# A change to a kernel

A Trainium2 kernel in raw Bass. Each change is traced through the code before it is run; then its result is given, and at the end why.

## The inputs

From the reference program:

~~~python
kernel_name = 'mk_flamingo_gated_d4_seqx_r8_5f686c'
~~~

The reference program's inputs, by name, type and shape:

~~~text
x: float32 [8, 128, 512]
ctx_4096: float32 [8, 128, 512]
mask_BxSxS2_bk0: bool [8, 128, 128]
g_xattn: float32 [4]
g_ffn: float32 [4]
L0_xattn_position_bias: float32 [32, 128, 128]
L0_xattn_ln_weight: float32 [512]
L0_xattn_w_q: float32 [4096, 512]
L0_xattn_w_k: float32 [4096, 512]
L0_xattn_w_v: float32 [4096, 512]
L0_xattn_w_out: float32 [512, 4096]
L0_ffn_W_base: float32 [512, 512]
L0_ffn_b_base: float32 [512]
L0_ffn_W_router: float32 [8, 512]
L0_ffn_A_stack: float32 [8, 16, 512]
L0_ffn_B_stack: float32 [8, 512, 16]
L1_xattn_Wq: float32 [1536, 512]
L1_xattn_Wk: float32 [384, 512]
L1_xattn_Wv: float32 [384, 512]
L1_xattn_Wo: float32 [512, 1536]
L1_ffn_W_base: float32 [512, 512]
L1_ffn_b_base: float32 [512]
L1_ffn_W_gate: float32 [8, 512]
L1_ffn_A: float32 [8, 16, 512]
L1_ffn_B: float32 [8, 512, 16]
L2_xattn_Wq: float32 [512, 512]
L2_xattn_bq: float32 [512]
L2_xattn_Wk: float32 [512, 512]
L2_xattn_bk: float32 [512]
L2_ffn_weight_q: int32 [512, 512]
L2_ffn_scale: float32 [512, 8]
L2_ffn_zp: float32 [512, 8]
L2_ffn_bias: float32 [512]
L3_xattn_Wq: float32 [512, 512]
L3_xattn_bq: float32 [512]
L3_xattn_Wk: float32 [512, 128]
L3_xattn_bk: float32 [128]
L3_xattn_Wv: float32 [512, 128]
L3_xattn_bv: float32 [128]
L3_xattn_Wo: float32 [512, 512]
L3_xattn_bo: float32 [512]
L3_ffn_w_gate: float32 [256, 512]
L3_ffn_s_wgate: float32 [256]
L3_ffn_w_up: float32 [256, 512]
L3_ffn_s_wup: float32 [256]
L3_ffn_w_down: float32 [512, 256]
L3_ffn_s_wdown: float32 [512]
L3_ffn_inv_gate: float32 [512]
L3_ffn_inv_up: float32 [512]
L3_ffn_inv_inter: float32 [256]
~~~

## The kernel

This version passes the check below. Parts that the changes do not touch are left out, as marked.

~~~python
from contextlib import ExitStack
from collections import namedtuple
import concourse.bass as bass
from concourse import mybir
F32 = mybir.dt.float32
F32R = mybir.dt.float32r
BF16 = mybir.dt.bfloat16
U8 = mybir.dt.uint8
U32 = mybir.dt.uint32
I32 = mybir.dt.int32
ALU = mybir.AluOpType
ACT = mybir.ActivationFunctionType
AX_X = mybir.AxisListType.X
P = 128
NB = 8
D = 512
DC = D // P
# ... lines 18 to 23 left out
NHP = H0 // 2
NE, RANK = 8, 16
# ... lines 26 to 34 left out
U3 = 2 * G3
QMAX = 127.0
ROUND = 12582912.0
SWIGLU_LIMIT = 10.0
# ... lines 39 to 45 stand in the diff
STEP_UNITS, STEP_COPIES = K_UNITS + Q_UNITS, K_UNITS + 1
UNITS_0, COPIES_0 = STEP_UNITS + V_UNITS, STEP_COPIES + V_UNITS
UNITS_2, COPIES_2 = 2 * STEP_UNITS + V_UNITS, 2 * STEP_COPIES + V_UNITS
UNITS_ALL = UNITS_0 + (NHP - 1) * STEP_UNITS + (NHP // 2 - 1) * V_UNITS
# ... lines 50 to 62 left out
def steps(eng, body):
    body(step_at(0))
    with eng.Fori(0, NHP // 2 - 2) as it:
        body(Step(2 * it + 1, 1, it + 1, UNITS_0 + STEP_UNITS + UNITS_2 * it, COPIES_0 + STEP_COPIES + COPIES_2 * it))
        body(Step(2 * it + 2, 0, it + 2, UNITS_0 + UNITS_2 + UNITS_2 * it, COPIES_0 + COPIES_2 + COPIES_2 * it))
    for p in range(NHP - 3, NHP):
        body(step_at(p))
PASSES = ((0, 0), (0, 1), (1, 0))
C_PARTS = [(c, slice(h * HT, (h + 1) * HT)) for c in range(2) for h in range(2)] + [(c, slice(0, NB * P)) for c in (2, 3)]
X_ORDER = [b for k in range(NPAIR) for b in (k, k + NPAIR)]
def build(nc, A, out):
    with ExitStack() as ctx:
        sems = {}
        def S(name):
            if name not in sems:
                sems[name] = ctx.enter_context(nc.semaphore(name))
            return sems[name]
        def sb(stack, name, shape, dt=F32):
            return stack.enter_context(nc.sbuf_tensor(name, shape, dt))
        banks2 = [ctx.enter_context(nc.psum_tensor(f"banks{k}", [P, 2, 512], F32)) for k in range(4)]
        def bank(n):
            return banks2[n // 2][:, n % 2, :]
        x_res = sb(ctx, "x_res", [P, NB, D])
        ident = sb(ctx, "ident", [P, P])
        iota8 = sb(ctx, "iota8", [P, NE])
# ... lines 88 to 94 left out
        ctx_a = ExitStack()
        ctx_w = ExitStack()
        c_raw = sb(ctx_w, "c_raw", [P, DC, NB * P])
        ctx_w.close()
# ... lines 99 to 102 left out
        ctx_w = ExitStack()
        stage_o = sb(ctx_w, "stage_o", [P, 7, 2, P])
        ctx_w.close()
        for m in "okqv":
            ctx_w = ExitStack()
            w_raw[m] = sb(ctx_w, f"w_raw_{m}", [P, w_cols[m]])
            ctx_w.close()
            if m == "v":
                ctx_w = ExitStack()
                x_raw = sb(ctx_w, "x_raw", [P, NB, D])
                ctx_w.close()
            if m == "q":
                ctx_w = ExitStack()
                s_last = sb(ctx_w, "s_last", [P, 2, 4, P])
                at_last = [sb(ctx_w, f"at_last{l}", [P, 2, HT], F32R) for l in range(2)]
                ctx_w.close()
            low = sb(ctx_a, f"w_{m}1", [P, w_cols[m]], F32R)
            w_part[m] = [sb(ctx_a, f"w_{m}0", [P, w_cols[m]], F32R), low]
        ctx_w = ExitStack()
        stage_q = sb(ctx_w, "stage_q", [P, 7, 2, P])
        ctx_w.close()
# ... lines 124 to 126 left out
        ctx_w = ExitStack()
        stage_a = sb(ctx_w, "stage_a", [P, 7, 2, P])
        diag = sb(ctx_w, "diag", [P, NB, P])
        ctx_w.close()
# ... lines 131 to 145 left out
        s_at = lambda p, g: (s_last if is_step(p, NHP - 1) and g >= 2 else sA)[:, g % 2]
        at_at = lambda l, p, g: (at_last if is_step(p, NHP - 1) and g < 2 else atT)[l][:, g % 2, :]
# ... lines 148 to 150 left out
        xrs = sb(ctx_a, "xrs", [P, 2, NB])
        ctx_a.close()
        ctx_b = ExitStack()
# ... lines 154 to 160 stand in the diff
        ctx_g = ExitStack()
        cT_lo = sb(ctx_g, "cT_part1", [P, DC, PT2], F32R)
        ctx_g.close()
        v1_lo1 = sb(ctx_f, "v1_part1_1", [P, 2, KV1 * HD1], F32R)
        sb(ctx_f, "cT_lo_rest", [P, DC * PT2 - 2 * KV1 * HD1])
        sb(ctx_f, "f0_rest", [P, 32])
# ... lines 167 to 172 stand in the diff
        sb(ctx_f, "f1_rest", [P, 32])
        ctx_f.close()
        xh = sb(ctx_b, "xh", [P, 2, D], BF16)
# ... lines 176 to 180 left out
        ctx_g = ExitStack()
        tb = {"f0": sb(ctx_g, "tb_f0", [P, D])}
        ctx_g.close()
        k1_lo[2] = sb(ctx_b, "k1_part1_2", [HD1, 2, 2 * P], F32R)
        tb.update({k: sb(ctx_b, "tb_" + k, [P, D]) for k in ("f1", "f2", "x3")})
        ctx_g = ExitStack()
        xn = sb(ctx_g, "xn", [P, 2, D])
        ctx_g.close()
        pT1_lo = sb(ctx_b, "pT1_part1", [P, 2, G1 * P], F32R)
        ctx_g = ExitStack()
        xnT = sb(ctx_g, "xnT", [P, DC, PT2])
        xb = sb(ctx_g, "xb", [P, 2, D])
        ctx_g.close()
        ctx_g = ExitStack()
        cTpp = [sb(ctx_g, "cT_part0", [P, DC, PT2], F32R), cT_lo]
        ctx_g.close()
        v1_lo = [sb(ctx_b, "v1_part1_0", [P, 2, KV1 * HD1], F32R), v1_lo1]
        sb(ctx_b, "cT_rest", [P, DC * PT2 - 2 * KV1 * HD1])
        pT1 = sb(ctx_b, "pT1", [P, 2, G1 * P], F32R)
        cTp = sb(ctx_b, "cTp", [P, DC, PT2])
        lg = sb(ctx_b, "lg", [P, 2, NE])
# ... lines 202 to 206 left out
        oh = sb(ctx_b, "oh", [P, 2, 3, NE])
        ctx_g = ExitStack()
        hs = sb(ctx_g, "hs", [P, 2, P])
        hsT = sb(ctx_g, "hsT", [P, 2, P])
        ctx_g.close()
# ... lines 212 to 215 left out
        ctx_1 = ExitStack()
        in_place, raw1 = {}, {}
        for n, cols in (("wq1", H1 * HD1), ("wk1", KV1 * HD1), ("wv1", KV1 * HD1)):
            high_1 = sb(ctx_1, n + "_0", [P, DC, cols], F32R)
            ctx_x = ExitStack()
            raw1[n] = sb(ctx_x, n + "_raw", [P, DC, cols])
            ctx_x.close()
            in_place[n] = [high_1, sb(ctx_1, n + "_1", [P, DC, cols], F32R)]
# ... lines 224 to 229 stand in the diff
            wo1_raw.append(sb(ctx_x, f"wo1_raw_{k}", [P, NCH, D]))
            ctx_x.close()
            wo1.append([high_1, sb(ctx_1, f"wo1_1_{k}", [P, NCH, D], F32R)])
        q1 = sb(ctx_1, "q1", [HD1, 2, G1, PT2], F32R)
        at1_hi = sb(ctx_1, "at1_0", [P, 2 * NCH, PT2], F32R)
        ctx_x = ExitStack()
        at1_raw = sb(ctx_x, "at1_raw", [P, 2 * NCH, PT2])
        ctx_x.close()
# ... lines 238 to 241 left out
        ctx_1.close()
        ctx_2 = ExitStack()
# ... lines 244 to 250 left out
        ctx_g = ExitStack()
        f1p = [sb(ctx_g, f"f1base_{l}", [P, DC, D], F32R) for l in range(2)]
        ctx_g.close()
        ctx_g = ExitStack()
        wg3 = sb(ctx_g, "wg3", [P, DC, 2 * I3])
        wd3 = sb(ctx_g, "wd3", [P, IC3, D])
        ctx_g.close()
# ... lines 258 to 263 left out
        ctx_p = ExitStack()
# ... lines 265 to 270 left out
        zp2 = sb(ctx_p, "zp2", [P, DC, D])
        ctx_x = ExitStack()
        raw2 = {m: sb(ctx_x, f"w{m}2_raw", [P, DC, D]) for m in "kq"}
        ctx_x.close()
        w2 = [sb(ctx_p, f"w2_{l}", [P, DC, D], F32R) for l in range(2)]
# ... lines 276 to 280 left out
        ctx_p.close()
        ctx_p = ExitStack()
# ... lines 283 to 303 left out
        ctx_p.close()
        ctx_2.close()
        ctx_b.close()
# ... lines 307 to 318 left out
        def pairs_split(eng, body, third, fourth, end):
            with eng.Fori(0, NPAIR - 2) as i:
                body(i, False)
            third()
            body(NPAIR - 2, False)
            fourth()
            body(NPAIR - 1, True)
            end()
        nothing = lambda: None
# ... lines 328 to 331 left out
        def _(sp):
            def load(slot, source):
                sp.dma_start(w_raw[slot][:, 0:source.shape[1]], source).then_inc(S(f"w{slot}_ld"), 16)
            def load_bias(n, par):
                if not (isinstance(n, int) and n < 2):
                    sp.wait_ge(S("s_added"), 4 * (n - 1))
# ... lines 338 to 352 left out
            for k, g in enumerate(("g_xattn", "g_ffn")):
# ... lines 354 to 364 left out
            def head_pair(s):
                p, par, turn, units, _ = s
                if is_step(p, NHP - 1):
                    return
                if par == 0:
                    sp.wait_ge(S("pj"), units)
                    if is_step(p, NHP - 2):
# ... lines 372 to 378 left out
                if is_step(p, NHP - 2):
                    load("k", A["w0o"][NHP - 1])
# ... lines 381 to 387 left out
            def load_ffn(f):
                w = ffn[f]
                sp.dma_start(w["ra"][:, :, 0:NE], A[f + "r"]).then_inc(S("ffn_ld"), 16)
                sp.dma_start(w["ra"][:, :, NE:], A[f + "a"]).then_inc(S("ffn_ld"), 16)
                sp.dma_start(w["base"][:], A[f + "base"]).then_inc(S("ffn_ld"), 16)
# ... lines 393 to 398 stand in the diff
            load_ctx(0)
            sp.wait_ge(S("res"), NB)
            sp.dma_start(wq1_raw[:], A["wq1"]).then_inc(S("wq1_ld"), 16)
            for t, n in ((wk1_raw, "wk1"), (wv1_raw, "wv1")):
                sp.dma_start(t[:], A[n]).then_inc(S("wkv1_ld"), 16)
            def out_weights(n, kv):
# ... lines 405 to 415 stand in the diff
                    if i + 1 < NPAIR or kv < KV1:
                        sp.wait_ge(S("x1_out"), 6 * i + used)
                        out_weights(KV1 * i + kv, kv % KV1)
                if i + 2 < NPAIR:
                    next_ctx(i + 2, i + 2)
            sp.wait_ge(S("x1_s"), NB * KV1)
            load_ffn("f1")
            sp.wait_ge(S("res"), NB * (L1X + 1))
# ... lines 424 to 430 left out
            for c in range(DC):
                for h in range(2):
                    g = 2 * c + h
                    for t, n in ((sc2, "sc2"), (zp2, "zp2")):
# ... lines 435 to 439 left out
            def next_ctk(i):
                sp.wait_ge(S("res"), NB * L2X + 2 * i)
# ... lines 442 to 462 left out
        def _(pool):
            pool.memset(neg_half[:], -0.5)
            pool.memset(ident[:], 0.0)
            pool.iota(iota8[:], pattern=[[1, NE]], base=0, channel_multiplier=0, allow_small_or_imprecise_dtypes=True)
            pool.drain()
            pool.affine_select(out=ident[:], in_=ident[:], compare_op=ALU.not_equal, fill=1.0, base=0,
                               pattern=[[-1, P]], channel_multiplier=1).then_inc(S("const_ready"), 1)
            def split(slot, n):
                pool.wait_ge(S(f"w{slot}_hi"), n + PARTS_0[slot])
                pool.tensor_tensor(w_part[slot][1][:], w_raw[slot][:], w_part[slot][0][:].bitcast(F32),
                                   ALU.subtract).then_inc(S(f"w{slot}_lo"), 1)
            for c in range(DC):
                t = slice(c * 2 * P, (c + 1) * 2 * P)
                pool.wait_ge(S("wk_hi"), min(c, 2) + 1)
                pool.tensor_tensor(w_part["k"][1][:, t], w_raw["k"][:, t], w_part["k"][0][:, t].bitcast(F32),
                                   ALU.subtract).then_inc(S("wk_lo"), 1)
            def first_values(c):
                v = V_PARTS[c]
                pool.wait_ge(S("wv_hi"), c + 1)
                pool.tensor_tensor(w_part["v"][1][:, v], w_raw["v"][:, v], w_part["v"][0][:, v].bitcast(F32),
                                   ALU.subtract).then_inc(S("wv_lo"), 1)
# ... lines 484 to 491 left out
            def head_pair(s):
                p, par, turn, _, _ = s
                if is_step(p, NHP - 1):
# ... lines 495 to 498 left out
                if par == 0 and not is_step(p, NHP - 2):
# ... lines 500 to 502 left out
                pool.wait_ge(S("var_ready"), n + 1)
                pool.tensor_tensor(rstd[:, 0:2], ve[:, 0:2], neg_half[:, 0:2], ALU.pow).then_inc(S("rstd_ready"), 1)
            def add_bias(L, i, t, js=(0, 1)):
# ... lines 506 to 511 stand in the diff
                def body(i, last):
                    add_bias(L, i, t)
                    if L != L2F:
# ... lines 515 to 518 left out
            def rest(parts, raw, name, n=1, c0=0, c1=DC):
                pool.wait_ge(S(name + "_hi"), n)
                for c in range(c0, c1):
                    e = pool.tensor_tensor(parts[1][:, c, :], raw[:, c, :], parts[0][:, c, :].bitcast(F32), ALU.subtract)
                if c1 == DC:
                    e.then_inc(S(name + "_lo"), 1)
            def context_rest(n):
                rest(cTpp, cTp, "cT", n + 1)
                pool.drain().then_inc(S("cT_used"), 1)
            def queries_rest(kv):
                k = slice(NCH * P * kv, NCH * P * (kv + 1))
                pool.wait_ge(S("w1_hi"), kv + 1)
                pool.tensor_tensor(wq1[1][:, :, k], wq1_raw[:, :, k], wq1[0][:, :, k].bitcast(F32), ALU.subtract)\
                    .then_inc(S("w1_lo"), 1)
            def x1_first():
                pool.wait_ge(S("xn_ready"), NB * (L0F - 1) + NB)
                queries_rest(0)
            def x1_end():
                pool.wait_ge(S("wkv1_lo"), 2)
                queries_rest(1)
                pool.wait_ge(S("ffn_out"), NB)
# ... lines 540 to 542 left out
            pairs_split(pool, ffn_pool(L0F, tb["f0"]), nothing, x1_first, x1_end)
            def out_rest(i, kv):
                for c in range(NCH):
                    pool.wait_ge(S("w1_hi"), KV1 + NCH * (KV1 * i + kv) + (max(c, 1) if kv == KV1 - 1 else c) + 1)
                    pool.tensor_tensor(wo1[kv % 2][1][:, c, :], wo1_raw[kv % 2][:, c, :],
                                       wo1[kv % 2][0][:, c, :].bitcast(F32), ALU.subtract).then_inc(S("w1_lo"), 1)
            def split_attended(i, kv, b):
                k, t = slice(NCH * (kv % 2), NCH * (kv % 2) + NCH), slice(b * P, (b + 1) * P)
                pool.wait_ge(S("x1_ah"), 4 * (KV1 * i + kv) + 3 + b)
                pool.tensor_tensor(at1[1][:, k, t], at1_raw[:, k, t], at1[0][:, k, t].bitcast(F32),
                                   ALU.subtract).then_inc(S("x1_at"), 1)
            def x1_pool(i, last):
                rsqrt(NPAIR * (L1X - 1) + i + 1)
# ... lines 556 to 561 left out
                        out_rest(i, 3)
                    if kv + 1 < KV1:
                        for b in range(2):
                            split_attended(i, kv, b)
# ... lines 566 to 577 stand in the diff
                context_rest(NPAIR)
            def x2_weights():
                pool.wait_ge(S("xn_ready"), NB * (L1F - 1) + NB)
                rest(wq2, raw2["q"], "wq2")
            pairs_split(pool, ffn_pool(L1F, tb["f1"]), nothing, x2_weights, x2_end)
            rsqrt(NPAIR * (L2X - 1) + 1)
            context_rest(NPAIR + 1)
            def x2_pool(i, last):
                if not last:
# ... lines 587 to 593 stand in the diff
            pool.memset(vbd[:], 0.0)
            pool.drain()
            pool.affine_select(out=kmask[:], in_=kmask[:], compare_op=ALU.is_ge, fill=0.0, base=0,
                               pattern=[[-HALF3, 2], [-HD3, KV3 // 2]], channel_multiplier=1)
            pool.drain()
            pool.affine_select(out=kmask[:], in_=kmask[:], compare_op=ALU.is_ge, fill=0.0, base=HD3 - 1,
# ... lines 600 to 602 left out
            pairs_ahead(pool, ffn_pool(L2F, tb["f2"]))
# ... lines 604 to 617 left out
            for U, i, u in units3:
# ... lines 619 to 635 left out
                if i == 0 and 2 <= u < 2 + DC + IC3:
# ... lines 637 to 639 left out
                    if c < DC:
                        e = pool.tensor_tensor(wg3[:, c, :], wg3[:, c, :], sgu3[:].rearrange("p w n -> p (w n)"), ALU.mult)
                    else:
# ... lines 643 to 649 stand in the diff
            f3_rsqrt(NPAIR - 1)
            for j in range(2):
                for w in range(2):
                    f3_smooth(NPAIR - 1, j, w)
        @block.scalar
        def _(act):
            def context_chunk(c, t=slice(0, NB * P), part=""):
                act.wait_ge(S(f"c{c}{part}_loaded"), 16)
                act.activation(cT[0][:, c, t], c_raw[:, c, t], ACT.Copy).then_inc(S("c_hi"), 1)
            def round_w(slot, n):
                act.wait_ge(S(f"w{slot}_ld"), 16 * (n + 1))
                act.activation(w_part[slot][0][:], w_raw[slot][:], ACT.Copy).then_inc(S(f"w{slot}_hi"), 1)
            def round_part(slot, t):
                act.activation(w_part[slot][0][:, t], w_raw[slot][:, t], ACT.Copy).then_inc(S(f"w{slot}_hi"), 1)
            def store_half(dst, src, done):
                act.wait_ge(S("pj"), done)
                act.activation(dst, src, ACT.Copy).then_inc(S("pj_out"), 1)
# ... lines 667 to 670 left out
            def round_q(n):
                act.wait_ge(S("q_sum"), n + 1)
                act.activation(w_part["q"][0][:], w_raw["q"][:], ACT.Copy).then_inc(S("wq_hi"), 1)
# ... lines 674 to 690 left out
            def rows_high(k):
                t = slice(k * P, (k + 1) * P)
                if k == NPAIR - 1:
                    act.wait_ge(S("xw_ready"), 3 * k + 2)
                    act.activation(xT[0][:, 0:2, :, t], stage[k][:, 0:2], ACT.Copy).then_inc(S("x_prep"), 1)
                    act.wait_ge(S("xw_ready"), 3 * k + 3)
                    act.activation(xT[0][:, 2:, :, t], stage[k][:, 2:], ACT.Copy).then_inc(S("x_prep"), 1)
                    return
                act.wait_ge(S("xw_ready"), 3 * k + 3)
                act.activation(xT[0][:, :, :, t], stage[k][:], ACT.Copy).then_inc(S("x_prep"), 1)
            def diagonal(k):
                for j, b in enumerate((k, k + NPAIR)):
                    e = act.activation(diag[:, b, :], ident[:], ACT.Copy, scale=xrs[:, 1, 2 * k + j:2 * k + j + 1])
# ... lines 704 to 729 left out
            def store_pT(p, g):
                act.wait_ge(S("tp"), 4 * p + g + 1)
                act.activation(pTA[:, g % 2, :], bank(4), ACT.Copy).then_inc(S("pT_ready"), 1)
            def store_at(p, g):
                act.wait_ge(S("pv"), 4 * p + g + 1)
                act.activation(at_at(0, p, g), bank(5), ACT.Copy).then_inc(S("at_hi"), 1)
            def head_pair(s):
                p, par, turn, units, _ = s
                last = is_step(p, NHP - 1)
# ... lines 739 to 744 left out
                if last:
                    store_pT(p, 0)
                    exps(p, 2)
                    store_at(p, 0)
# ... lines 749 to 754 stand in the diff
                    store_at(p, 3)
                    return
                keys(0)
# ... lines 758 to 770 left out
                if par == 0 and not is_step(p, NHP - 2):
# ... lines 772 to 780 left out
            def store_xnT(L, i, js=(0, 1), banks=(0, 1)):
                for j in js:
                    act.wait_ge(S("tr"), NB * (L - 1) + 2 * i + j + 1)
                    src, t = bank(banks[j]).rearrange("p (c t) -> p c t", c=DC), slice(j * P, (j + 1) * P)
                    if L in WHOLE:
                        act.activation(xnT[:, :, t], src, ACT.Copy).then_inc(S("xnT_ready"), 1)
                    if L in PARTS:
                        act.activation(xnTp[0][:, :, t], src, ACT.Copy).then_inc(S("xnT_hi"), 1)
            def high(part, raw, name):
                act.activation(part[:], raw, ACT.Copy).then_inc(S(name + "_hi"), 1)
# ... lines 791 to 795 left out
            def ffn_act(L):
                second = int(L == L1F)
                def body(i, last):
                    for j in range(2):
                        act.wait_ge(S("ffn_top"), NB * second + 2 * i + j + 1)
                        act.activation(e2[:, j, :], m8[:, j, 0:1], ACT.Exp, bias=m8[:, j, 1:2], scale=-1.0)\
                           .then_inc(S("ffn_e2"), 1)
                    for j in range(2):
                        act.wait_ge(S("ffn_hst"), NB * second + 2 * i + j + 1)
                        act.activation(hsT[:, j, :], bank(2 + j)[:, 256:256 + P], ACT.Copy).then_inc(S("ffn_hsT"), 1)
                    store_next(L, i, last)
                return body
            def x1_act(i, last):
                for c in range(NCH):
                    act.wait_ge(S("k1_mm"), NCH * i + c + 1)
                    src = bank(2 + c).rearrange("p (s b t) -> p b s t", s=2, b=2)
                    act.activation(k1[:, c].rearrange("p b (s t) -> p b s t", s=2), src[0:HD1], ACT.Copy)
                    act.activation(k1[c * BLK:(c + 1) * BLK, G1 - 1].rearrange("p b (s t) -> p b s t", s=2), src[HD1:P],
                                   ACT.Copy).then_inc(S("k1_ready"), 1)
                def queries(kv, c0, c1):
                    act.wait_ge(S("q1_mm"), 8 * i + 2 * kv + c0 // 2 + 1)
                    src = bank(6 + c0 // 2).rearrange("p (c t) -> p c t", c=2)
                    act.activation(q1[:, kv % 2, c0:c1, :], src[0:HD1, 0:c1 - c0], ACT.Copy, scale=float(HD1) ** -0.5)
                    for c in range(c0, c1):
                        e = act.activation(q1[c * BLK:(c + 1) * BLK, kv % 2, G1 - 1, :], src[HD1:P, c - c0], ACT.Copy,
# ... lines 821 to 830 left out
                def probsT(kv, b):
                    for t in range(2):
                        act.wait_ge(S("x1_tp"), 2 * (8 * i + 2 * kv + b) + t + 1)
                        act.activation(pT1[:, t, :], bank(t), ACT.Copy).then_inc(S("x1_pT_hi"), 1)
                def out_high(kv, c0=0, c1=NCH):
                    if c0 == 0:
                        act.wait_ge(S("wo1_ld"), 16 * (KV1 * i + kv + 1))
                    for c in range(c0, c1):
                        act.activation(wo1[kv % 2][0][:, c, :], wo1_raw[kv % 2][:, c, :], ACT.Copy)\
# ... lines 840 to 844 left out
                def attended(kv, b, heads=True, rest=True):
                    src, t = bank(2 + 2 * b).rearrange("p (h t) -> p h t", h=G1), slice(b * P, (b + 1) * P)
                    c0 = NCH * (kv % 2)
                    if heads:
                        act.wait_ge(S("x1_pv"), 8 * i + 2 * kv + b + 1)
                        act.activation(at1_raw[0:HD1, c0:c0 + NCH, t], src[0:HD1, 0:NCH], ACT.Copy)
                    if rest:
                        for c in range(NCH):
                            e = act.activation(at1_raw[HD1:P, c0 + c, t], src[c * BLK:(c + 1) * BLK, G1 - 1], ACT.Copy)
                        e.then_inc(S("x1_ah"), 1)
                def attended_high(kv, b):
                    k, t = slice(NCH * (kv % 2), NCH * (kv % 2) + NCH), slice(b * P, (b + 1) * P)
                    act.activation(at1[0][:, k, t], at1_raw[:, k, t], ACT.Copy).then_inc(S("x1_ah"), 1)
# ... lines 858 to 887 left out
                else:
                    act.wait_ge(S("ffn_ld"), 128)
# ... lines 890 to 902 left out
            def x2_act(i, last):
# ... lines 904 to 908 left out
                for j in range(2):
                    act.wait_ge(S("x2_tp"), 2 * i + j + 1)
                    act.activation(pT2[:, j, :], bank(2 + j)[:, 0:P], ACT.Copy).then_inc(S("x2_pT"), 1)
# ... lines 912 to 954 left out
            def f3_input(i):
                for j in range(2):
                    for w in range(2):
                        act.wait_ge(S("f3_tr"), 4 * i + 2 * j + w + 1)
                        act.activation(qTs[:, w, :, j * P:(j + 1) * P], bank(2 * j + w).rearrange("p (c t) -> p c t", c=DC),
                                       ACT.Copy, bias=-ROUND).then_inc(S("f3_qT"), 1)
# ... lines 961 to 971 left out
            def x1_queries(kv):
                k = slice(NCH * P * kv, NCH * P * (kv + 1))
                act.activation(wq1[0][:, :, k], wq1_raw[:, :, k], ACT.Copy).then_inc(S("w1_hi"), 1)
# ... lines 975 to 1028 left out
        def _(pe):
# ... lines 1030 to 1096 left out
            def out_product(p, b, dst, start=True, stop=True):
                w = wo_final if is_step(p, NHP - 1) else wo_
                if b == 0:
                    pe.wait_ge(S("at_lo"), 4 * p + 3)
                    if is_step(p, NHP - 1):
                        pe.wait_ge(S("wk_lo"), NHP + DC)
# ... lines 1103 to 1113 left out
            def head_pair(s):
# ... lines 1115 to 1167 left out
                if last:
# ... lines 1169 to 1175 left out
                    pe.wait_ge(S("s_added"), 4 * p + 1)
                    scores(2)
                    begin(5, 1)
                    pe.wait_ge(S("s_added"), 4 * p + 2)
# ... lines 1180 to 1187 left out
                    pe.wait_ge(S("s_added"), 4 * p + 4)
# ... lines 1189 to 1196 left out
                    for b, dst in enumerate((0, 1, 6, 7)):
# ... lines 1198 to 1244 left out
            def wait_parts(L, i, j):
                pe.wait_ge(S("xnT_lo"), NB * PARTS[L] + 2 * i + j + 1)
            def split_product(dst, w, x, c0=0, c1=DC):
                for c in range(c0, c1):
                    for n, (l, r) in enumerate(PASSES):
                        mm = pe.matmul(dst, w(l, c), x(r, c), start=c == 0 and n == 0,
# ... lines 1251 to 1257 stand in the diff
                        for c in range(DC):
                            mm = pe.matmul(bank(2 + j)[:, 0:NE + P], xnT[:, c, j * P:(j + 1) * P], w["ra"][:, c, :],
                                           start=c == 0, stop=c == DC - 1)
                        mm.then_inc(S("ffn_ra"), 1)
# ... lines 1262 to 1277 stand in the diff
                    turn_next(L, i, last)
                    for j in range(2):
                        pe.wait_ge(S("ffn_hsT"), NB * second + 2 * i + j + 1)
                        pe.matmul(bank(4 + j), hsT[:, j, :], w["up"][:], start=False, stop=True).then_inc(S("ffn_out"), 1)
                pe.wait_ge(S("ffn_ld"), 64 * (second + 1))
                pairs_ahead(pe, body)
            def x1_pe(i, last):
                wait_parts(L1X, i, 1)
                for s, t in ((1, xnTp), (0, cTpp)):
                    if s == 0:
                        pe.wait_ge(S("cT_lo"), i + 1)
                    for n in range(NCH):
                        if s == 1 and n == 2:
                            pe.wait_ge(S("res"), NB * L1X)
# ... lines 1292 to 1295 left out
                def queries(kv, k0, k1, c0=0, c1=DC):
                    for k in range(k0, k1):
                        n = (NCH * kv + k) * P
                        mm = split_product(bank(6 + k // 2)[:, (k % 2) * PT2:(k % 2 + 1) * PT2],
                                           lambda l, c: wq1[l][:, c, n:n + P], lambda r, c: xnTp[r][:, c, :], c0, c1)
                        if k > 0 and c1 == DC:
                            mm.then_inc(S("q1_mm"), 1)
                pe.wait_ge(S("res"), NB * L1X + 2 * i)
                pe.wait_ge(S("w1_lo"), 1)
                queries(0, 0, NCH)
                for s, t in enumerate((cTpp, xnTp)):
# ... lines 1307 to 1312 left out
                def scores(kv, b):
                    q, k = (q1[:, kv % 2], q1_lo[:, kv % 2]), (k1[:, kv], k1_lo[kv])
                    for h in range(G1):
# ... lines 1316 to 1319 left out
                        for n, (l, r) in enumerate(PASSES):
                            mm = pe.matmul(bank(2 + 2 * b + h // 2)[:, (h % 2) * PT2:(h % 2 + 1) * PT2],
                                           q[l][:, h, b * P:(b + 1) * P], k[r][:, b, :], start=n == 0,
                                           stop=n == len(PASSES) - 1)
# ... lines 1324 to 1343 left out
                def project(kv, b, c0=0, c1=NCH):
# ... lines 1345 to 1349 left out
                    for c in range(c0, c1):
                        for n, (l, r) in enumerate(PASSES):
                            mm = pe.matmul(bank(6 + b), at1[l][:, NCH * k + c, b * P:(b + 1) * P], wo1[k][r][:, c, :],
                                           start=k == 0 and c == 0 and n == 0,
                                           stop=k == 1 and c == NCH - 1 and n == len(PASSES) - 1)
# ... lines 1355 to 1398 left out
            def x2_queries(i):
                wait_parts(L2X, i, 1)
                x2_product(wq2, xnTp, 2, "q2_mm")
            def x2_pe(i, last):
                turn_next(L2X, i, last)
                pe.wait_ge(S("k2_ready"), 4 * i + 4)
                pe.wait_ge(S("res"), NB * L2X + 2 * i)
# ... lines 1406 to 1426 left out
            def f2_pe(i, last):
                for j in range(2):
                    wait_parts(L2F, i, j)
                    pe.wait_ge(S("res"), NB * L2F + 2 * i + j - 1)
# ... lines 1431 to 1591 left out
            turn_xn(L0F, 0)
            ffn_pe(L0F, "f0")
            pe.wait_ge(S("wkv1_lo"), 2)
            pairs_ahead(pe, x1_pe)
            ffn_pe(L1F, "f1")
            pe.wait_ge(S("wq2_lo"), 1)
            x2_queries(0)
            pe.wait_ge(S("wk2_lo"), 1)
# ... lines 1600 to 1610 stand in the diff
            for i in range(NPAIR - 1):
                f3_turn(i + 1)
                f3_gate_up(i + 1, 0)
# ... lines 1614 to 1631 left out
        def _(dve):
            dve.sem_inc(S("at_lo"), 1)
            dve.sem_inc(S("o_added"), 2)
            def weight_sums(n):
# ... lines 1636 to 1639 left out
                dve.tensor_tensor(w[:, WS3], w[:, W11], w[:, WS3], ALU.subtract)
                dve.tensor_tensor(w[:, WS2], w[:, WS1], w[:, W11], ALU.subtract)
                dve.drain()
                dve.tensor_tensor(w[:, WS4], w[:, W12], w[:, WS2], ALU.subtract).then_inc(S("q_sum"), 1)
            for n, (c, t) in enumerate(C_PARTS):
                dve.wait_ge(S("c_hi"), n + 1)
                dve.tensor_tensor(cT[1][:, c, t], c_raw[:, c, t], cT[0][:, c, t].bitcast(F32),
                                  ALU.subtract).then_inc(S("c_lo"), 1)
# ... lines 1648 to 1664 left out
            def x_apply(n):
                dve.wait_ge(S("a_rstd"), n + 1)
                for k in range(n * NPAIR, (n + 1) * NPAIR):
                    b = X_ORDER[k]
                    dve.tensor_scalar(x_res[:, b, :], x_res[:, b, :], mv[:, k, 0:1], xrs[:, 0, k:k + 1], ALU.subtract,
# ... lines 1670 to 1676 left out
            def rows_sums(k):
# ... lines 1678 to 1684 left out
                dve.tensor_tensor(x[:, XT1], x[:, XT3], x[:, X11], ALU.subtract)
                dve.drain()
                dve.tensor_tensor(x[:, XT3], x[:, X22], x[:, XT3], ALU.subtract)
                dve.tensor_tensor(x[:, XT2], x[:, X22], x[:, XT1], ALU.subtract)
                dve.drain()
                dve.tensor_tensor(x[:, XT4], x[:, XT2], x[:, X21], ALU.subtract).then_inc(S("xw_ready"), 1)
            def rows_low(k, part=0, s0=0, s1=7):
                t = slice(k * P, (k + 1) * P)
                dve.wait_ge(S("x_prep"), NPAIR + k + part + 1)
                dve.tensor_tensor(xT[1][:, s0:s1, :, t], stage[k][:, s0:s1], xT[0][:, s0:s1, :, t].bitcast(F32),
                                  ALU.subtract).then_inc(S("x_split"), 1)
# ... lines 1696 to 1701 left out
            dve.tensor_tensor(w_part["q"][1][:], w_raw["q"][:], w_part["q"][0][:].bitcast(F32),
                              ALU.subtract).then_inc(S("wq_lo"), 1)
# ... lines 1704 to 1738 left out
            def ln_apply(n, b0):
# ... lines 1740 to 1742 left out
                for j in range(2):
                    dve.tensor_scalar(xn[:, j, :], x_res[:, b0 + j, :], mv[:, j, 0:1], rstd[:, j:j + 1],
                                      ALU.subtract, ALU.mult).then_inc(S("xn_ready"), 1)
            def head_pair(s):
                p, par, turn, units, copies = s
                first, last, gated = is_step(p, 0), is_step(p, NHP - 1), is_step(p, NHP - 2)
                def scores(g):
# ... lines 1750 to 1753 left out
                    dve.tensor_tensor(s_at(p, g), bank(2 + h).rearrange("p (t k) -> p t k", t=4),
                                      pbias[:, par, h, :].unsqueeze(1).to_broadcast([P, 4, P]), ALU.add)\
                       .then_inc(S("s_added"), 1)
# ... lines 1757 to 1771 left out
                def rest(g):
                    dve.wait_ge(S("at_hi"), 4 * p + g + 1)
                    dve.tensor_tensor(at_at(1, p, g), bank(5), at_at(0, p, g).bitcast(F32), ALU.subtract)\
                       .then_inc(S("at_lo"), 1)
# ... lines 1776 to 1856 left out
            def part_lo(L, i, j):
                if L in PARTS:
                    dve.wait_ge(S("xnT_hi"), NB * PARTS[L] + 2 * i + j + 1)
                    t = slice(j * P, (j + 1) * P)
                    dve.tensor_tensor(xnTp[1][:, :, t], bank(j).rearrange("p (c t) -> p c t", c=DC),
                                      xnTp[0][:, :, t].bitcast(F32), ALU.subtract).then_inc(S("xnT_lo"), 1)
# ... lines 1863 to 1868 left out
            def ffn_dve(L, gate, scaling):
                second = int(L == L1F)
                def body(i, last):
                    next_stats(i)
                    for j in range(2):
                        dve.wait_ge(S("ffn_ra"), NB * second + 2 * i + j + 1)
# ... lines 1875 to 1883 left out
                    dve.wait_ge(S("ffn_e2"), NB * second + 2 * i + 2)
# ... lines 1885 to 1903 left out
                    if last and L == L0F:
                        for n, (w, raw) in enumerate(((wk1, wk1_raw), (wv1, wv1_raw))):
                            dve.wait_ge(S("wkv1_hi"), n + 1)
                            dve.tensor_tensor(w[1][:], raw[:], w[0][:].bitcast(F32), ALU.subtract).then_inc(S("wkv1_lo"), 1)
                    next_lo(L, i, last)
                    for j in range(2):
                        dve.wait_ge(S("ffn_out"), NB * second + 2 * i + j + 1)
                        dve.wait_ge(S("xb_ready"), NB * second + 2 * i + j + 1)
# ... lines 1912 to 1916 left out
            def x1_dve(i, last):
# ... lines 1918 to 1929 left out
                for c in range(NCH):
# ... lines 1931 to 1934 left out
                    dve.tensor_tensor(by_set(k1_lo[G1 - 1][t]), src[HD1:P], by_set(k1[t, G1 - 1].bitcast(F32)),
                                      ALU.subtract).then_inc(S("k1_lo"), 1)
                queries_lo(0, 0, 2)
                queries_lo(0, 2, NCH)
                for s in range(2):
                    for b in range(2):
# ... lines 1941 to 1943 left out
                        dve.tensor_tensor(v1_lo[b][:, s, :], bank(2 + 2 * b + s)[:, 0:KV1 * HD1], v1[:, b, s, :].bitcast(F32),
                                          ALU.subtract).then_inc(S("v1_ready"), 1)
# ... lines 1946 to 1985 left out
                def last_attended(b):
                    k, t = slice(NCH, 2 * NCH), slice(b * P, (b + 1) * P)
                    dve.wait_ge(S("x1_ah"), 4 * (KV1 * i + KV1 - 1) + 2 * b + 2)
                    dve.tensor_tensor(at1[1][:, k, t], at1_raw[:, k, t], at1[0][:, k, t].bitcast(F32),
                                      ALU.subtract).then_inc(S("x1_at"), 1)
# ... lines 1991 to 2039 left out
            def f3_apply(i):
                dve.wait_ge(S("f3_rstd"), i + 1)
                for j in range(2):
                    dve.tensor_scalar(xh[:, j, :], x_res[:, 2 * i + j, :], mv[:, 2 + j, 0:1], rstd[:, 2 + j:3 + j],
                                      ALU.subtract, ALU.mult).then_inc(S("f3_xh"), 1)
# ... lines 2045 to 2059 left out
            def x3_dve():
# ... lines 2061 to 2088 left out
                def split_weights(c):
                    dve.wait_ge(S("f3_ws"), c + 2)
                    if c < DC:
                        dve.tensor_copy(wg3p[0][:, c, :], wg3[:, c, :]).then_inc(S("wf_hi"), 1)
# ... lines 2093 to 2097 left out
                    if c == IC3 - 1:
                        e.then_inc(S("wf_lo"), 1)
# ... lines 2100 to 2224 left out
            def f3_products(i):
                for j in range(2):
                    dve.wait_ge(S("f3_out"), 2 * i + j + 1)
# ... lines 2228 to 2233 stand in the diff
            dve.wait_ge(S("wkq2_ld"), 64)
            dve.tensor_scalar(bq2[:], bq2[:], float(D) ** -0.5, None, ALU.mult).then_inc(S("scaled"), 1)
            def f2_offsets():
                dve.wait_ge(S("f2_ld"), 16 * (1 + 4 * DC))
                for c in range(DC):
                    dve.tensor_tensor(zp2[:, c, :], w2q[:, c, :], zp2[:, c, :], ALU.subtract)
            def f2_scales():
                dve.drain()
                for c in range(DC):
                    dve.tensor_tensor(zp2[:, c, :], zp2[:, c, :], sc2[:, c, :], ALU.mult)
                dve.drain().then_inc(S("scaled"), 1)
            next_stats(0)
            next_apply(L2X, 0)
# ... lines 2247 to 2253 left out
            pairs_split(dve, f2_dve, nothing, nothing, nothing)
# ... lines 2255 to 2295 left out
def kernel(**inputs):
# ... lines 2297 to 2304 left out
    def head_blocks(w):
        w = w.reshape(NHP, 2, P, 2, 2, P).transpose(0, 5, 1, 3, 4, 2).reshape(NHP, P, 4, 2 * P)
        return w[:, :, [0, 1, 3, 2]].reshape(NHP, P, 8 * P)
    def heads(w):
        return w.reshape(NHP, 2 * P, DC, P).transpose(0, 3, 2, 1).reshape(NHP, P, DC * 2 * P)
    def head_quads(w):
        return w.reshape(NHP // 2, 4 * P, DC, P).transpose(0, 3, 2, 1).reshape(NHP // 2, P, DC * 4 * P)
# ... lines 2312 to 2321 left out
    arrays = {
# ... lines 2323 to 2325 left out
        "pbias": I["L0_xattn_position_bias"].reshape(NHP, 2, P, P), "ln_w": columns(I["L0_xattn_ln_weight"]),
        "w0q": head_blocks(I["L0_xattn_w_q"]), "w0k": heads(I["L0_xattn_w_k"]), "w0v": head_quads(I["L0_xattn_w_v"]),
        "w0o": I["L0_xattn_w_out"].T.reshape(NHP, 2, P, D).transpose(0, 2, 1, 3).reshape(NHP, P, 2 * D),
        "f0r": chunks(I["L0_ffn_W_router"].T), "f0a": chunks(I["L0_ffn_A_stack"].reshape(NE * RANK, D).T),
        "f0base": chunks(I["L0_ffn_W_base"].T), "f0up": I["L0_ffn_B_stack"].transpose(0, 2, 1).reshape(NE * RANK, D),
        "b_f0": I["L0_ffn_b_base"],
        "f1r": chunks(I["L1_ffn_W_gate"].T), "f1a": chunks(I["L1_ffn_A"].reshape(NE * RANK, D).T),
# ... lines 2333 to 2356 left out
~~~

## The check

Each version is built for the chip and then run in the instruction-level simulator with its race detector on. The run must end, and the outputs must be finite and agree with the reference within bounds. A version can fail by a data race, a semaphore race, a deadlock, NaN or inf, wrong values, a read of memory that it has not written, or a refusal by the build. The simulator fills memory that was never written with NaN and refuses most reads of bytes that still belong to an earlier tile.

## Change 1, to the kernel above

~~~diff
--- before.py
+++ after.py
@@ -39,7 +39,7 @@
 NGROUP = 64
 L0F, L1X, L1F, L2X, L2F, L3X, L3F = range(1, 8)
 WHOLE = {L0F: 0, L1F: 1, L3X: 2}
-PARTS = {L1X: 0, L1F: 1, L2X: 2, L2F: 3}
+PARTS = {L0F: 0, L1X: 1, L1F: 2, L2X: 3, L2F: 4}
 BUSY = 13
 BUSY_END = 6
 Q_UNITS, K_UNITS, V_UNITS = 7, 4, NB
@@ -154,7 +154,8 @@
         ctx_f = ExitStack()
         ffn = {}
         ctx_g = ExitStack()
-        ffn["f0"] = dict(base=sb(ctx_g, "f0base", [P, DC, D]), ra=sb(ctx_g, "f0ra", [P, DC, NE + NE * RANK]),
+        sb(ctx_g, "f0_parts", [P, DC * D])
+        ffn["f0"] = dict(ra=sb(ctx_g, "f0ra", [P, DC, NE + NE * RANK]),
                          up=sb(ctx_g, "f0up", [P, D]))
         ctx_g.close()
         xnTp = [sb(ctx_f, f"xnT_part{l}", [P, DC, PT2], F32R) for l in range(2)]
@@ -167,6 +168,9 @@
         ctx_g = ExitStack()
         ffn["f1"] = dict(base=sb(ctx_g, "f1base", [P, DC, D]), ra=sb(ctx_g, "f1ra", [P, DC, NE + NE * RANK]),
                          up=sb(ctx_g, "f1up", [P, D]))
+        ctx_g.close()
+        ctx_g = ExitStack()
+        f0_hi = sb(ctx_g, "f0base_0", [P, DC, D], F32R)
         ctx_g.close()
         q1_lo = sb(ctx_f, "q1_part1", [HD1, 2, G1, PT2], F32R)
         k1_lo = {kv: sb(ctx_f, f"k1_part1_{kv}", [HD1, 2, 2 * P], F32R) for kv in (0, 1)}
@@ -224,6 +228,12 @@
         wq1, wk1, wv1 = (in_place[n] for n in ("wq1", "wk1", "wv1"))
         wq1_raw, wk1_raw, wv1_raw = (raw1[n] for n in ("wq1", "wk1", "wv1"))
         wo1, wo1_raw = [], []
+        ctx_g = ExitStack()
+        ffn["f0"]["base"] = sb(ctx_g, "f0base", [P, DC, D])
+        ctx_g.close()
+        ctx_g = ExitStack()
+        f0p = [f0_hi, sb(ctx_g, "f0base_1", [P, DC, D], F32R)]
+        ctx_g.close()
         for k in range(2):
             high_1 = sb(ctx_1, f"wo1_0_{k}", [P, NCH, D], F32R)
             ctx_x = ExitStack()
@@ -393,6 +403,7 @@
                 sp.dma_start(w["up"][:], A[f + "up"]).then_inc(S("ffn_ld"), 16)
             def load_ctx(i):
                 sp.dma_start(cTp[:], A["ctxT"][:, :, bass.ds(i * PT2, PT2)]).then_inc(S("cT_ld"), 16)
+            sp.wait_ge(S("s_added"), 4 * (NHP - 1) + 1)
             load_ffn("f0")
             for k in ("f0", "f1", "f2", "x3"):
                 sp.dma_start(tb[k][:], row(A["b_" + k])).then_inc(S("tb_ld"), 16)
@@ -405,11 +416,12 @@
                 if not (isinstance(n, int) and n == 0):
                     sp.wait_ge(S("wo1_ld"), 16 * n)
                 sp.dma_start(wo1_raw[kv % 2][:], A["wo1"][:, NCH * kv:NCH * (kv + 1), :]).then_inc(S("wo1_ld"), 16)
-            out_weights(0, 0)
-            out_weights(1, 1)
             def next_ctx(n, i):
                 sp.wait_ge(S("cT_used"), n)
                 load_ctx(i)
+            sp.wait_ge(S("ffn_out"), NB)
+            out_weights(0, 0)
+            out_weights(1, 1)
             next_ctx(1, 1)
             for i in range(NPAIR):
                 for kv, used in ((2, 1), (3, 3), (4, 4), (5, 6)):
@@ -506,6 +518,12 @@
                 for j in js:
                     pool.wait_ge(S("res"), NB * L + 2 * i + j - 1)
                     pool.tensor_tensor(xb[:, j, :], x_res[:, 2 * i + j, :], t[:], ALU.add).then_inc(S("xb_ready"), 1)
+            def base_rest(parts, raw, n):
+                pool.wait_ge(S("wf_hi"), n)
+                for c in range(DC):
+                    pool.tensor_tensor(parts[1][:, c, :], raw[:, c, :], parts[0][:, c, :].bitcast(F32),
+                                       ALU.subtract).then_inc(S("wf_lo"), 1)
+            base_rest(f0p, ffn["f0"]["base"], 1)
             rsqrt(0)
             pool.wait_ge(S("tb_ready"), 1)
             def ffn_pool(L, t):
@@ -566,12 +584,7 @@
                 if not last:
                     context_rest(i + 1)
             pairs_ahead(pool, x1_pool)
-            def base_rest():
-                pool.wait_ge(S("wf_hi"), 1)
-                for c in range(DC):
-                    pool.tensor_tensor(f1p[1][:, c, :], ffn["f1"]["base"][:, c, :], f1p[0][:, c, :].bitcast(F32),
-                                       ALU.subtract).then_inc(S("wf_lo"), 1)
-            base_rest()
+            base_rest(f1p, ffn["f1"]["base"], 2)
             def x2_end():
                 pool.wait_ge(S("xn_ready"), NB * (L1F - 1) + NB + 2)
                 rest(wk2, raw2["k"], "wk2")
@@ -587,7 +600,7 @@
                     rsqrt(NPAIR * (L2X - 1) + i + 2)
                 if not (isinstance(i, int) and i + 2 >= NPAIR):
                     context_rest(NPAIR + i + 2)
-            pairs_split(pool, x2_pool, lambda: rest(w2, zp2, "wf", 2), nothing, nothing)
+            pairs_split(pool, x2_pool, lambda: rest(w2, zp2, "wf", 3), nothing, nothing)
             rsqrt(NPAIR * (L2F - 1) + 1)
             pool.wait_ge(S("res"), NB * (L2X + 1))
             pool.memset(kmask[:], 1.0)
@@ -643,7 +656,7 @@
                         e = pool.tensor_tensor(wd3[:, c - DC, :], wd3[:, c - DC, :], sd3[:], ALU.mult)
                     e.then_inc(S("f3_ws"), 1)
                 if i == 1 and u < DC:
-                    pool.wait_ge(S("wf_hi"), u + 3)
+                    pool.wait_ge(S("wf_hi"), u + 4)
                     e = pool.tensor_tensor(wg3p[1][:, u, :], wg3[:, u, :], wg3p[0][:, u, :].bitcast(F32), ALU.subtract)
                     if u == DC - 1:
                         e.then_inc(S("wf_lo"), 1)
@@ -749,6 +762,8 @@
                     store_pT(p, 1)
                     exps(p, 3)
                     store_at(p, 1)
+                    act.wait_ge(S("ffn_ld"), 64)
+                    act.activation(f0p[0][:], ffn["f0"]["base"][:], ACT.Copy).then_inc(S("wf_hi"), 1)
                     store_pT(p, 2)
                     store_at(p, 2)
                     store_pT(p, 3)
@@ -1251,7 +1266,7 @@
                                        stop=c == DC - 1 and n == len(PASSES) - 1)
                 return mm
             def ffn_pe(L, f):
-                w, second = ffn[f], int(L == L1F)
+                w, parts, second = ffn[f], (f0p, f1p)[L == L1F], int(L == L1F)
                 def body(i, last):
                     for j in range(2):
                         wait_xnT(L, i, j)
@@ -1262,16 +1277,12 @@
                     for j in range(2):
                         pe.wait_ge(S("res"), NB * L + 2 * i + j - 1)
                         t = slice(j * P, (j + 1) * P)
-                        if second:
-                            wait_parts(L, i, j)
+                        wait_parts(L, i, j)
                         for c in range(DC):
-                            if second:
-                                if j == 0:
-                                    pe.wait_ge(S("wf_lo"), c + 1)
-                                for n, (l, r) in enumerate(PASSES):
-                                    pe.matmul(bank(4 + j), xnTp[l][:, c, t], f1p[r][:, c, :], start=c == 0 and n == 0, stop=False)
-                            else:
-                                pe.matmul(bank(4 + j), xnT[:, c, t], w["base"][:, c, :], start=c == 0, stop=False)
+                            if j == 0:
+                                pe.wait_ge(S("wf_lo"), DC * second + c + 1)
+                            for n, (l, r) in enumerate(PASSES):
+                                pe.matmul(bank(4 + j), xnTp[l][:, c, t], parts[r][:, c, :], start=c == 0 and n == 0, stop=False)
                     for j in range(2):
                         pe.wait_ge(S("ffn_hs"), NB * second + 2 * i + j + 1)
                         pe.transpose(bank(2 + j)[:, 256:256 + P], hs[:, j, :], ident[:]).then_inc(S("ffn_hst"), 1)
@@ -1600,11 +1611,11 @@
             pe.wait_ge(S("res"), NB * L2X)
             x2_keys(0, range(DC))
             pairs_ahead(pe, x2_pe)
-            pe.wait_ge(S("wf_lo"), DC + 1)
+            pe.wait_ge(S("wf_lo"), 2 * DC + 1)
             pairs_ahead(pe, f2_pe)
             pe.wait_ge(S("x3_ld"), 7 * 16)
             x3_pe()
-            pe.wait_ge(S("wf_lo"), DC + 3)
+            pe.wait_ge(S("wf_lo"), 2 * DC + 3)
             f3_gate_up(0, 0)
             f3_gate_up(0, 1)
             pe.wait_ge(S("res"), NB * L3F)
@@ -2228,6 +2239,8 @@
                     dve.scalar_tensor_tensor(out=x_res[:, 2 * i + j, :], in0=bank((2 if i == NPAIR - 1 else 6) + j),
                                              scalar=isc[:, i, j:j + 1],
                                              in1=x_res[:, 2 * i + j, :], op0=ALU.mult, op1=ALU.add).then_inc(S("res"), 1)
+            for j in range(2):
+                part_lo(L0F, 0, j)
             ffn_dve(L0F, 4, 2.0)
             pairs_ahead(dve, x1_dve)
             ffn_dve(L1F, 5, 1.0)
~~~

### Trace

1. Hunks in order.
- PARTS gains L0F at 0 and the others shift by one; this feeds the xnT_hi and xnT_lo thresholds.
- `f0_parts` [P, DC*D] takes the place of f0base at the start of ctx_f.
- `f0_hi` is put at f1base's address.
- Raw f0base and `f0base_1` are put in ctx_1 behind wv1, where wo1 of slot 0 begins.
- SP waits s_added >= 4*(NHP-1)+1 before load_ffn("f0").
- out_weights(0,0) and (1,1) move behind ffn_out >= NB.
- Pool's base_rest takes arguments and runs for f0 before rsqrt(0), and for f1 with n=2. wf_hi thresholds become 3 and u+4.
- ACT rounds f0 in the last pair, after store_at(p,1).
- ffn_pe uses three passes for both layers, and wf_lo thresholds grow by DC.
- DVE calls part_lo(L0F,0,j) before ffn_dve.

2. Do the xnT parts keep clear of f0's other weights? xnTp is two tiles of DC*PT2*4 = 4*256*4 = 4096 B, 8192 B together. `f0_parts` is 4*512*4 = 8192 B. So ra starts at 8192 from ctx_f's base, exactly behind xnTp. ra plus up is 2176+2048 = 4224 B, which matches cT_lo (4096) plus f0_rest (128). cT_lo is first written by context_rest, reached in x1_end behind `pool.wait_ge(S("ffn_out"), NB)` as far as the printed lines show. The L0F use of xnTp touches no L0F weight.

3. f0_hi spans 12416 to 20608, over f1base and the later q1_lo tile. Its last reader is the base product of L0F. q1_lo and k1_lo are written in x1_dve, which DVE enters only after waiting for every ffn_out of L0F. load_ffn("f1") waits x1_s >= NB*KV1. Neither meets a live f0_hi.

4. What is under f0_hi while the last head pair runs? c_raw is the first tile after ctx_a is opened, 16384 B, and the context parts presumably follow; lines 99 to 102 are left out. ACT writes f0_hi after `act.wait_ge(S("pv"), 4 * p + g + 1)` with g=1 of the last pair. The last pair's keys are projected one pair earlier: ACT's head_pair returns before `keys(0)` when last. TensorE matmuls complete in order, so that pv also covers the earlier projections. If the area is the context, it is dead by then. The printed lines contradict nothing here.

5. Raw f0base at wo1's start: which attention tile lies under it? The offset is ctx_b's tiles plus wq1, wk1 and wv1. With 96-row heads that is 49152+12288+12288 B beyond ctx_1's base. Lines 99 to 102 and 212 to 215, which help fix the two sides, are left out. The DMA is guarded by DVE's first bias add of the last pair, hence by all DVE work before it and by PE's first scores of that pair. A tile dead after the previous pair would be covered; one used by later groups would not. This remains open, since the tile's name cannot be formed from the printed lines.

6. Is f0base in place with f0base_1 legal? Pool subtracts f0_hi chunk c from raw chunk c into the same address, element for element, in the pattern of `low = sb(ctx_a, ...)`. It waits wf_hi >= 1, which ACT raises on completing the copy, itself behind ffn_ld >= 64 = four DMAs of 16. All four are complete at 64, as no other ffn_ld increment is in flight until f1. The operands are SBUF only, so Pool may take them.

7. Overlap with wo1: f0base is 8192 B, wo1_0_0 is NCH*D*4 = 3*512*4 = 6144 B, so the first 2048 B of wo1_raw_0 are shared. Both out_weights calls now follow ffn_out >= NB. PE raises ffn_out on the matmul behind every base product, NB in all, so f0base_1 is no longer read. wo1_0_0 itself is written by out_high after `act.wait_ge(S("wo1_ld"), ...)`, so it is behind the same point. wq1_raw, wk1_raw and wv1_raw sit below f0base, and their earlier load is harmless to it.

8. Could the move deadlock? SP after wkv1 loads waits ffn_out >= NB. L0F needs ffn_ld, tb_ld, wkv1_ld and f0's parts, all issued earlier. The first cT load precedes it as well. next_ctx(1,1) waits cT_used >= 1, produced after the same ffn_out. The visible first use of wo1_ld outside SP is in x1_act. No cycle appears.

9. Deadlock in the last pair: ACT blocks on ffn_ld after store_at(p,1). SP needs the first s_added of the last pair, made by DVE from scores issued before. PE's `pe.wait_ge(S("s_added"), 4 * p + 1)` precedes scores(2), so that increment does not depend on later ACT work. SP's lines 381 to 387 are left out; nothing shown there waits on a later ACT result. Pool reaches base_rest after its head pairs and waits wf_hi 1, which ACT gives unaided.

10. Counts. wf_hi: f0 1, f1 2, w2 3, then wg3 chunk u is 4+u, agreeing with u+4. wf_lo: f0 gives 1..4, so PE waits 0+c+1; f1 gives 5..8, PE waits DC+c+1. w2 makes 2*DC+1 = 9, and the f3 pair makes 2*DC+3 = 11. The single f1 wait in Pool is n=2. These agree. Within wf_lo only Pool runs until f3, so no early value is met by another engine.

11. xnT_hi and xnT_lo: L0F gives 1..8, L1X begins at 8*1+1. store_xnT sends hi for L0F because L is in PARTS. For i=0, DVE's two added calls wait xnT_hi >= 1 and 2 and give xnT_lo 1 and 2; PE waits 1 and 2. For i=1, next_lo must call part_lo; its lines 1863 to 1868 are left out, and that it does is a guess. For i=3 last, it turns to L1X with thresholds 9 and 10.

12. Bank j and xnTp reuse: ACT copies bank(j) whole, then high; DVE reads bank(j) after the high copy completes, so the two never read it together. PE's wait_parts for both j stands before turn_next, so the next transposes find banks 0 and 1 free. ACT's next write to xnTp follows tr, which follows the base matmuls in TensorE order. DVE's low write follows xnT_hi. No conflict arises.

13. Arithmetic: bank(4+j) starts only at c == 0 and n == 0, covers three passes with F32R on both sides, and ends with the fp32 up product with start=False. The ra products use other banks, 2+j, and hst goes to columns 256 onward of those. In the first layer high*high + high*low + low*high restores nearly fp32 accuracy, so values should not shift.

14. Weighing: no fault follows from the printed lines. The riskiest new access is the raw f0base DMA into the late part of the attention space, closed only by `sp.wait_ge(S("s_added"), 4 * (NHP - 1) + 1)`. If it failed, it would be as a race with a tile still live in the last pair. The reuse by wo1 is closed by `sp.wait_ge(S("ffn_out"), NB)`. The forecast is a pass.

Verdict before the run: it passes the check (chance of passing: 74 in 100).

### Result

The version passed the check.

## Why change 1 passed

A near version read memory that it had not written, or went out of bounds:

~~~text
RuntimeError: Attempt to read data for sbuf tensor f0base_1 (id: 91) accessed memory that's potentially conflicting with
  - xnT (line 81, 
~~~

From that version to this one:

~~~diff
--- before.py
+++ after.py
@@ -199,10 +199,4 @@
         cTpp = [sb(ctx_g, "cT_part0", [P, DC, PT2], F32R), cT_lo]
         ctx_g.close()
-        ctx_g = ExitStack()
-        ffn["f0"]["base"] = sb(ctx_g, "f0base", [P, DC, D])
-        ctx_g.close()
-        ctx_g = ExitStack()
-        f0p = [f0_hi, sb(ctx_g, "f0base_1", [P, DC, D], F32R)]
-        ctx_g.close()
         v1_lo = [sb(ctx_b, "v1_part1_0", [P, 2, KV1 * HD1], F32R), v1_lo1]
         sb(ctx_b, "cT_rest", [P, DC * PT2 - 2 * KV1 * HD1])
@@ -235,4 +229,10 @@
         wq1_raw, wk1_raw, wv1_raw = (raw1[n] for n in ("wq1", "wk1", "wv1"))
         wo1, wo1_raw = [], []
+        ctx_g = ExitStack()
+        ffn["f0"]["base"] = sb(ctx_g, "f0base", [P, DC, D])
+        ctx_g.close()
+        ctx_g = ExitStack()
+        f0p = [f0_hi, sb(ctx_g, "f0base_1", [P, DC, D], F32R)]
+        ctx_g.close()
         for k in range(2):
             high_1 = sb(ctx_1, f"wo1_0_{k}", [P, NCH, D], F32R)
@@ -404,4 +404,5 @@
             def load_ctx(i):
                 sp.dma_start(cTp[:], A["ctxT"][:, :, bass.ds(i * PT2, PT2)]).then_inc(S("cT_ld"), 16)
+            sp.wait_ge(S("s_added"), 4 * (NHP - 1) + 1)
             load_ffn("f0")
             for k in ("f0", "f1", "f2", "x3"):
@@ -416,9 +417,10 @@
                     sp.wait_ge(S("wo1_ld"), 16 * n)
                 sp.dma_start(wo1_raw[kv % 2][:], A["wo1"][:, NCH * kv:NCH * (kv + 1), :]).then_inc(S("wo1_ld"), 16)
-            out_weights(0, 0)
-            out_weights(1, 1)
             def next_ctx(n, i):
                 sp.wait_ge(S("cT_used"), n)
                 load_ctx(i)
+            sp.wait_ge(S("ffn_out"), NB)
+            out_weights(0, 0)
+            out_weights(1, 1)
             next_ctx(1, 1)
             for i in range(NPAIR):
~~~

The easiest break is where raw f0base and f0base_1 live. Each is DC*D*4 = 8192 B, at one address. SP loads raw f0base, Pool's base_rest turns it into f0base_1 in place, and every base product of L0F reads f0base_1. During that layer ACT writes `xnT[:, :, t]` and Pool writes `xb[:, j, :]`.

The near version opened their groups right after cT_part0's group, at the same base as `xnT`. There xnT (4096 B) and xb (4096 B) fill exactly those 8192 B. The message names a read of f0base_1 against xnT. The reader is likely the TensorE base product, the only reader of `parts[1]`.

The passing version opens the groups after wv1, so neither xnT nor xb shares a byte. The passing version also adds two guards for the new place:
- `sp.wait_ge(S("s_added"), 4 * (NHP - 1) + 1)` delays the load until the last pair's first bias add.
- `sp.wait_ge(S("ffn_out"), NB)` keeps the wo1 loads off until the last base product. wo1_0_0 takes 3*512*4 = 6144 B, so the wo1_raw_0 load would hit the last 2048 B of f0base_1.

Versions lacking only one of these waits: not run. The deciding rule comes from the check: most reads of bytes that still belong to an earlier tile are refused.

On a chip. No chip run of this version is shown, and a pass in the simulator leaves that open.

The trace in hindsight. The forecast was right. Step 7 decided much of it: the 2048 shared bytes and the wait on ffn_out. The trace never set f0base against xnT and xb, the tiles L0F itself writes, which is where the near version broke; the printed declarations show them apart in this version.

Steps 4 and 5 rested on left-out declarations, step 8 on the left-out placing of the first context_rest, and step 11 on a guess about next_lo. The pass settles, for the simulator, that the early load of f0base meets no live attention tile, that f0_hi overwrites nothing live, and that the waits form no cycle.

To carry over. When a weight tile is moved into space shared through closed stacks, compare its byte range with every tile the consuming layer itself writes, then with the tiles used before its load and those loaded after its last read.
